# A change to a kernel

A Trainium2 kernel in raw Bass. Each change is traced through the code before it is run; then its result is given, and at the end why.

## The inputs

From the reference program:

~~~python
kernel_name = 'mk_recurrent_d1_jaxref_r4_ee35cf'
_drawn_inputs = setup_inputs
def setup_inputs(seed: int=0):
    np.random.seed(seed)
    _w = jnp.asarray
    def _L0_attn_setup():
        import jax, jax.numpy as jnp
        import numpy as np
        N_HEADS = 16
        ROPE_BASE = 10000.0
        def _rope(x):
            B, L, H, Dh = x.shape
            half = Dh // 2
            inv_freq = 1.0 / ROPE_BASE ** (jnp.arange(0, half, dtype=jnp.float32) / half)
            ang = jnp.arange(L, dtype=jnp.float32)[:, None] * inv_freq[None, :]
            cos = jnp.concatenate([jnp.cos(ang), jnp.cos(ang)], axis=-1).astype(x.dtype)
            sin = jnp.concatenate([jnp.sin(ang), jnp.sin(ang)], axis=-1).astype(x.dtype)
            cos = cos[None, :, None, :]
            sin = sin[None, :, None, :]
            x1, x2 = (x[..., :half], x[..., half:])
            rot = jnp.concatenate([-x2, x1], axis=-1)
            return x * cos + rot * sin
        key = jax.random.key(seed)
        k1, k2, k3 = jax.random.split(key, 3)
        B, L, D = (2, 512, 256)
        x = jax.random.normal(k1, (B, L, D), dtype=jnp.float32)
        w_qkv = jax.random.normal(k2, (3 * D, D), dtype=jnp.float32) * D ** (-0.5)
        w_out = jax.random.normal(k3, (D, D), dtype=jnp.float32) * D ** (-0.5)
        return {'x': x, 'w_qkv': w_qkv, 'w_out': w_out}
    _L0_attn_in = _L0_attn_setup()
    def _L0_ffn_setup():
        import jax, jax.numpy as jnp
        import numpy as np
        B, S, H, E, D = (4, 1024, 256, 8, 64)
        key = jax.random.key(seed)
        k0, k1, k2, k3, k4 = jax.random.split(key, 5)
        scale_h = 1.0 / np.sqrt(H)
        scale_d = 1.0 / np.sqrt(D)
        return {'x': jax.random.normal(k0, (B, S, H), dtype=jnp.float32), 'gate_w': jax.random.normal(k1, (E, H), dtype=jnp.float32) * scale_h, 'wg': jax.random.normal(k2, (E, H, D), dtype=jnp.float32) * scale_h, 'wu': jax.random.normal(k3, (E, H, D), dtype=jnp.float32) * scale_h, 'wd': jax.random.normal(k4, (E, D, H), dtype=jnp.float32) * scale_d}
    _L0_ffn_in = _L0_ffn_setup()
    _d = {'L0_attn_x': _L0_attn_in['x'], 'L0_attn_w_qkv': _L0_attn_in['w_qkv'], 'L0_attn_w_out': _L0_attn_in['w_out'], 'L0_ffn_gate_w': _L0_ffn_in['gate_w'], 'L0_ffn_wg': _L0_ffn_in['wg'], 'L0_ffn_wu': _L0_ffn_in['wu'], 'L0_ffn_wd': _L0_ffn_in['wd']}
    _x0 = _d['L0_attn_x']
    _d['L0_attn_x'] = jax.random.normal(jax.random.fold_in(jax.random.key(seed), 1), (2, 2048, 256), dtype=_x0.dtype)
    del _x0
    return _d
def setup_inputs(seed=0):
    import zlib
    import numpy as np
    out = dict(_drawn_inputs(seed))
    spreads = {}
    factors = {}
    for name, (base, spread) in spreads.items():
        noise = np.random.default_rng([zlib.crc32(name.encode()), seed]).standard_normal(out[name].shape)
        drawn = base * np.exp(spread * noise) if base else spread * noise
        out[name] = jnp.asarray(drawn.astype(out[name].dtype))
    for name, factor in factors.items():
        out[name] = (out[name] * factor).astype(out[name].dtype)
    return out
~~~

## The kernel

This version passes the check below. Parts that the changes do not touch are left out, as marked.

~~~python
import concourse.bass as bass
from concourse import mybir
from contextlib import ExitStack
def layer_kernel(nc, x_in, w_in, wout_in, wg_in, wu_in, wd_in, rope_in, ident_in, rank_in, out):
    F32, BF16, F32R = mybir.dt.float32, mybir.dt.bfloat16, mybir.dt.float32r
    ALU, ACT, AX = mybir.AluOpType, mybir.ActivationFunctionType, mybir.AxisListType
    B, L, D = 2, 2048, 256
    H, DH = 16, 16
    E, DE = 8, 64
    P = 128
    NT = B * L // P
    GT = 4
    NG = NT // GT
    W = GT * P
    KC = D // P
    KB = L // P
    XCUT = (0, GT, 2 * GT, 4 * GT, NT)
    LAG = 2
    EARLY = KB + 4
    NF = NT + E - 1
    ZR = 3
    FG = 3
    XR = 3
    SC = 14
    FB = 2
    QK = 2 * D
    VG = D + E
    NPART = 2
    KR = 3 * DH
    KS = KR + NPART
    ABASE = 64
    HM = 2 * KC
    NM = NPART * HM
    NH = B * H
    QT = L // W
    SCALE = DH ** -0.5
    EPS = 1e-5
    NC = B * KC
    NR = 4
    CP = NH // 2 // NC
    LOADS = 4
    CUTS = 4
    NBB = 3
    PVB = 3
    AB = 4
    AHEAD = KB + 5
    x_v = x_in.rearrange("b (t p) d -> p (b t) d", p=P)
    out_v = out.rearrange("b (t p) d -> p (b t) d", p=P)
    ctx = ExitStack()
    with ctx:
        def sb(name, shape, dt=F32):
            return ctx.enter_context(nc.sbuf_tensor(name, shape, dt))
        def sem(name):
            return ctx.enter_context(nc.semaphore(name))
        parts_d = nc.dram_tensor("parts_d", (NPART, 2, B * D, L), F32, kind="Internal").ap()
        onum_d = nc.dram_tensor("onum_d", (B * D, L), F32, kind="Internal").ap()
        orec_d = nc.dram_tensor("orec_d", (NH, L), F32, kind="Internal").ap()
        xs_d = nc.dram_tensor("xs_d", (NF * P, D), F32, kind="Internal").ap()
        ys_d = nc.dram_tensor("ys_d", (NF * P, D), F32, kind="Internal").ap()
        x_sb = sb("x_sb", [P, NT, D])
        v_sb = sb("v_sb", [P, NT, D])
        gate = sb("gate", [P, NT, D])
        rope = sb("rope", [P, NT, 3 * DH // 2])
        ident = sb("ident", [P, P])
        before_b = sb("before_b", [P, P], BF16)
        ones_b = sb("ones_b", [P, P], BF16)
        rank = sb("rank", [P, E])
        mean = sb("mean", [P, NT])
        rstd = sb("rstd", [P, NT])
        qs = [sb(f"qs{i}", [P, L]) for i in range(2)]
        ks = [sb(f"ks{i}", [P, L]) for i in range(2)]
        ARENA = 18800
        arena = sb("arena", [P, ARENA])
        at = [0]
        def cut(shape, dt=F32):
            n = 1
            for s in shape:
                n *= s
            words = n * (2 if dt == BF16 else 4) // 4
            flat = arena[:, at[0]:at[0] + words]
            at[0] += words
            assert at[0] <= ARENA
            if dt == BF16:
                flat = flat.bitcast(BF16)
            if len(shape) == 1:
                return flat
            names = "abcd"[:len(shape)]
            return flat.rearrange(f"p ({' '.join(names)}) -> p {' '.join(names)}", **dict(zip(names, shape)))
        w_sb = cut([KC, QK + VG])
        xnT = [cut([KC, W]) for _ in range(2)]
        qk_s = [cut([QK]) for _ in range(GT)]
        setup_at = at[0]
        stats = cut([NT, 6])
        tmp = cut([4, NT])
        at[0] = setup_at
        ra = [cut([QK]) for _ in range(2)]
        rb = [cut([QK]) for _ in range(2)]
        rq = [cut([QK]) for _ in range(2)]
        logits = cut([NT, E])
        GROUPS_END = at[0]
        at[0] = 0
        onum = cut([NC, L])
        orec = cut([L])
        HEADS_AT = at[0]
        assert HEADS_AT >= GROUPS_END
        at[0] = 0
# ... lines 107 to 116 left out
        at[0] = HEADS_AT
# ... lines 118 to 126 left out
        after_prob, at[0] = at[0], res_at
        res = [cut([2, D]) for _ in range(NR)]
        assert at[0] <= after_prob
        at[0] = after_prob
# ... lines 131 to 134 left out
        after_zeros, at[0] = at[0], zeros_at
# ... lines 136 to 143 left out
        at[0] = after_zeros
# ... lines 145 to 153 left out
        ps = ctx.enter_context(nc.psum_tensor("ps", [P, 8, 512], F32))
        def bank_b(i):
            return ps[:, i, :].bitcast(BF16)
        x_loaded = [sem(f"x_loaded{i}") for i in range(len(XCUT) - 1)]
        first_loaded = sem("first_loaded")
        weights_loaded = sem("weights_loaded")
        stats_done = sem("stats_done")
        dve_step = sem("dve_step")
        var_ready = sem("var_ready")
        std_ready = sem("std_ready")
        centered = sem("centered")
        xn_ready = sem("xn_ready")
        xt_done = sem("xt_done")
        xt_out = sem("xt_out")
        qkv_done = sem("qkv_done")
        qkv_out = sem("qkv_out")
        rotated = sem("rotated")
# ... lines 171 to 201 left out
        first_ones = sem("first_ones")
# ... lines 203 to 224 left out
        PSTORES = 16 * NPART * 2
        NW = 2
        NP = NH // 2
        BUSES = [[len(range((i - s) % NBB, KB * QT, NBB)) for i in range(NBB)] for s in range(2)]
        PAIR_BUSES = [BUSES[0][i] + BUSES[1][i] for i in range(NBB)]
        NB2 = KB // 2
        ENDT = KB // 2
        SETUP_STEPS = 14
        from_one = [*pv_done, *exp_done, *o_out, *o_stored, *a_reduced, *spread_in, *rec_stored]
        counters_set = sem("counters_set")
        def past(n):
            return n + 1
        def b_bank(s, kb, c):
            return (kb * QT + c + s) % NBB
        def b_before(pi, s, kb, c):
            bank = b_bank(s, kb, c)
            return pi * PAIR_BUSES[bank] + (s * BUSES[0][bank] + (kb * QT + c) // NBB)
        block = ctx.enter_context(nc.Block())
        def stack_loads(eng, head, qstack, kstack, base, done):
            rows = bass.ds(head * DH, DH)
            eng.dma_start(qstack[base:base + 2 * DH, :],
                          parts_d[0, 0, rows, :].unsqueeze(0).to_broadcast([2, DH, L])).then_inc(done, 16)
            eng.dma_start(qstack[base + 2 * DH:base + 3 * DH, :], parts_d[1, 0, rows, :]).then_inc(done, 16)
            eng.dma_start(kstack[base:base + 2 * DH, :], parts_d[:, 1, rows, :]).then_inc(done, 16)
            eng.dma_start(kstack[base + 2 * DH:base + 3 * DH, :], parts_d[0, 1, rows, :]).then_inc(done, 16)
        @block.sync
        def _(sp):
            for i, (lo, hi) in enumerate(zip(XCUT, XCUT[1:])):
                sp.dma_start(x_sb[:, lo:hi, :], x_v[:, lo:hi, :]).then_inc(x_loaded[i], 16)
            sp.wait_ge(counters_set, 1)
            def clear_rows(i):
                sp.wait_ge(pads_zeroed, 1)
                sp.dma_start(xs_d[i * ZR * P:(i + 1) * ZR * P, :].rearrange("(p z) d -> p z d", z=ZR),
                             zeros).then_inc(rows_zeroed, 16)
            for p in range(NT // 2):
                b, t = divmod(p, KB // 2)
                sp.wait_ge(pt_out, 2 * p + 2)
                for m in range(NPART * 2):
                    a, qk = divmod(m, 2)
                    sp.dma_start(parts_d[a, qk, b * D:(b + 1) * D, t * 2 * P:(t + 1) * 2 * P].rearrange(
                        "(c p) t -> p c t", p=P),
                        pst[p % 2][:, m * KC:(m + 1) * KC, :]).then_inc(parts_stored[p % 2], 16)
                if p == NT // 4 - 1:
                    for i in range(2):
                        sp.wait_ge(parts_stored[i], PSTORES * NT // 8)
                    sp.wait_ge(first_ones, 2)
                    stack_loads(sp, 0, qs[0], ks[0], ABASE, a_loaded[0])
                if p == NT // 4:
                    stack_loads(sp, 0, qs[0], ks[0], 0, loaded[0])
                if p == NT // 4 + 1:
                    stack_loads(sp, 1, qs[1], ks[1], ABASE, a_loaded[1])
                if p == NT // 4 + 2:
                    stack_loads(sp, 1, qs[1], ks[1], 0, loaded[1])
                if p < NF // ZR:
                    clear_rows(p)
            def load_a(head, s):
                stack_loads(sp, head, qs[s], ks[s], ABASE, a_loaded[s])
            def load(head, s):
                stack_loads(sp, head, qs[s], ks[s], 0, loaded[s])
            def shift(head, s):
                sp.wait_ge(mrow_ready, head + 1)
                for q in range(4):
                    sp.dma_start(qs[s][KR:KS, :].rearrange("a (t q i) -> a t q i", q=4, i=32)[:, :, q, :],
                                 mrow[32 * q:32 * (q + 1), :]).then_inc(shift_loaded[s], 16)
            def store_sums(head, s, pi):
                sp.wait_ge(o_out[s], past(pi + 1))
                sp.wait_ge(rec_stored[s], past(pi * 16))
                sp.dma_start(spread[s], osb[s][0:P:32, :]).then_inc(spread_in[s], 16)
                for c in range(QT):
                    sp.dma_start(onum_d[bass.ds(head * DH, DH), c * W:(c + 1) * W],
                                 osb[s][32 * c + 1:32 * c + 1 + DH, :]).then_inc(o_stored[s], 16)
            def store_inverse(head, s, pi):
                sp.wait_ge(rec_ready[s], pi + 1 + s)
                sp.dma_start(orec_d[bass.ds(head, 1), :].rearrange("h (c t) -> (h c) t", t=L // P),
                             spread[s]).then_inc(rec_stored[s], 16)
            def load_chunk(m, p0, p1):
                rows = slice(p0 * 2 * DH, p1 * 2 * DH)
                heads = slice((m * CP + p0) * 2, (m * CP + p1) * 2)
                if m:
                    sp.wait_ge(chunk_weighed, m)
                for s in range(2):
                    sp.wait_ge(o_stored[s], past(16 * QT * (m * CP + p1)))
                sp.dma_start(onum[rows, m, :], onum_d[m * P + rows.start:m * P + rows.stop, :]).then_inc(chunk_loaded, 16)
                for s in range(2):
                    sp.wait_ge(rec_stored[s], past(16 * (m * CP + p1)))
                src = orec_d[heads, :].unsqueeze(1).to_broadcast([(p1 - p0) * 2, DH, L])
                sp.dma_start(orec[rows, :], src).then_inc(chunk_loaded, 16)
            shift(0, 0)
            for i in range(2):
# ... lines 314 to 316 left out
            def load_sorted(g):
                if g >= XR:
                    sp.wait_ge(xs_turned, (g - XR + 1) * FG)
                sp.dma_start(xs[g % XR], xs_d[g * FG * P:(g + 1) * FG * P, :].rearrange(
                    "(z p) d -> p z d", p=P)).then_inc(xs_loaded[g % XR], 16)
            def store_sorted(g):
                sp.wait_ge(y_out, (g + 1) * FG)
                sp.dma_start(ys_d[g * FG * P:(g + 1) * FG * P, :].rearrange("(z p) d -> p z d", p=P),
                             ysb[g % XR]).then_inc(y_stored[g % XR], 16)
            def load_experts():
                sp.wait_ge(won_ready, 1)
                for k in range(KC):
                    for i, src in enumerate((wg_in, wu_in)):
                        sp.dma_start(wgu[:, k, :, i * DE:(i + 1) * DE],
                                     src[:, k, :].rearrange("p (e f) -> p e f", f=DE)).then_inc(expert_weights, 16)
                for i in range(2):
                    sp.dma_start(wd2[0:DE, :, :].rearrange("p (c i) d -> p c i d", i=2)[:, :, i, :],
                                 wd_in[i * DE:(i + 1) * DE, :, :]).then_inc(expert_weights, 16)
            def experts():
                sp.wait_ge(rows_sorted, 16 * NT)
                for g in range(XR):
                    load_sorted(g)
                for g in range(NF // FG):
                    if XR <= g + XR - 1 < NF // FG:
                        load_sorted(g + XR - 1)
                    store_sorted(g)
# ... lines 343 to 362 left out
            for m in range(NC):
# ... lines 364 to 366 left out
                if m == 0:
                    for i in range(XR):
                        sp.wait_ge(y_stored[i], 16 * len(range(i, NF // FG, XR)))
                if not peeled:
                    load_chunk(m, 0, CP)
# ... lines 372 to 376 left out
        def _(act):
            for dst, src in ((ident[:], ident_in), (w_sb, w_in)):
                act.dma_start(dst, src).then_inc(first_loaded, 16)
            for dst, src in ((rope[:], rope_in), (rank[:], rank_in)):
                act.dma_start(dst, src).then_inc(weights_loaded, 16)
            act.dma_start(wo_sb, wout_in).then_inc(wo_loaded, 16)
            act.wait_ge(counters_set, 1)
            act.wait_ge(var_ready, 1)
            nc.scalar.activation(tmp[:, 3, 0:GT], tmp[:, 2, 0:GT], ACT.Sqrt).then_inc(std_ready, 1)
            def xt_copy(n, i):
                act.wait_ge(xt_done, n * 2 + (i + 1))
                if n > 1:
                    act.wait_ge(qkv_done, (n - 1) * GT)
                nc.scalar.copy(xnT[n % 2][:, :, i * 2 * P:(i + 1) * 2 * P],
                               ps[:, 4, :].rearrange("p (k t) -> p k t", k=KC)).then_inc(xt_out, 1)
            def qkv_copy(t):
                o = 2 * (t % 2)
                act.wait_ge(qkv_done, t + 1)
                if t >= GT:
                    act.wait_ge(rotated, t - GT + 1)
                nc.scalar.copy(qk_s[t % GT], ps[:, o, :])
                nc.scalar.copy(v_sb[:, t:t + 1, :], ps[:, o + 1, 0:D].unsqueeze(1))
                nc.scalar.copy(logits[:, t, :], ps[:, o + 1, D:VG]).then_inc(qkv_out, 1)
            def high_part(t):
                p, half = divmod(t, 2)
                act.wait_ge(pt_done, t + 1)
                if p >= 2 and half == 0:
                    act.wait_ge(parts_stored[p % 2], p // 2 * PSTORES)
                nc.scalar.copy(pst[p % 2][:, 0:HM, half * P:(half + 1) * P].bitcast(F32R),
                               ps[:, 5, :].rearrange("p (m t) -> p m t", m=HM)).then_inc(hi_out, 1)
            xt_copy(0, 0)
            xt_copy(0, 1)
            act.wait_ge(var_ready, 2)
            nc.scalar.activation(tmp[:, 3, GT:NT], tmp[:, 2, GT:NT], ACT.Sqrt).then_inc(std_ready, 1)
            for t in range(NT):
                n, j = divmod(t, GT)
                qkv_copy(t)
                if j < 2 and n + 1 < NG:
                    xt_copy(n + 1, j)
                if t >= LAG:
                    high_part(t - LAG)
            for t in range(NT - LAG, NT):
                high_part(t)
            act.wait_ge(counts_done, 1)
            nc.scalar.copy(counts, ps[:, 0, 0:2 * E]).then_inc(counts_out, 1)
            for i in range(2):
                act.wait_ge(parts_stored[i], PSTORES * NT // 4)
            def turned_out(i):
                act.wait_ge(xs_turned, i + 1)
                nc.scalar.copy(xsT[i % 2], ps[:, AB, 0:D].rearrange("p (k t) -> p k t", k=KC)).then_inc(xs_out, 1)
            def experts():
                turned_out(0)
                for i in range(NF + 2):
                    if i < NF:
                        act.wait_ge(hid_done, i + 1)
                        if i >= 2:
                            act.wait_ge(inter_ready, i - 1)
                        nc.scalar.activation(hr[i % 2], ps[:, AB + 1, 0:DE], ACT.Relu).then_inc(relu_done, 1)
                    if i + 1 < NF:
                        turned_out(i + 1)
                    if i >= 2:
                        act.wait_ge(y_done, i - 1)
                        g, z = divmod(i - 2, FG)
                        if g >= XR and z == 0:
                            act.wait_ge(y_stored[g % XR], g // XR * 16)
                        nc.scalar.activation(ysb[g % XR][:, z, :], ps[:, AB + 3, 0:D], ACT.Silu).then_inc(y_out, 1)
                act.wait_ge(xs_out, NF)
                nc.scalar.activation(xsT[0][:, 0, 0:1], xsT[0][:, 0, 0:1], ACT.Exp)
            def sums_out(s, pi):
                act.wait_ge(pv_done[1], past(pi * KB + (s + 1) * NB2))
                act.wait_ge(spread_in[s], past(pi * 16))
                act.wait_ge(o_stored[s], past(pi * (16 * QT)))
                nc.scalar.copy(osb[s], ps[:, PVB, :]).then_inc(o_out[s], 1)
            def exps(pi, s, first):
                for kb in range(KB):
                    act.wait_ge(pv_done[kb % 2], past(pi * KB + (s * NB2 + kb // 2)))
                    for c in range(QT):
                        bank = b_bank(s, kb, c)
                        act.wait_ge(scored[bank], b_before(pi, s, kb, c) + 1)
                        nc.scalar.activation(prob[kb % 2][:, c * W:(c + 1) * W], ps[:, bank, :], ACT.Exp,
                                             scale=SCALE).then_inc(exp_done[bank], 1)
                        if kb == 0 and c == 2 and not first:
                            sums_out(1 - s, pi - 1 + s)
# ... lines 460 to 469 left out
            for b in range(B):
                for i in range(ENDT):
                    n = b * ENDT + i
                    act.wait_ge(res_ready[n % NR], n // NR + 1)
                    act.dma_start(out_v[:, 2 * n:2 * n + 2, :], res[n % NR]).then_inc(res_stored[n % NR], 16)
            for i in range(NR):
                act.wait_ge(res_stored[i], 16 * B * ENDT // NR)
        @block.vector
        def _(dve):
            base, count = [0], [0]
            def link(ins, wait=True):
                count[0] += 1
                ins.then_inc(dve_step, 1)
                if wait:
                    dve.wait_ge(dve_step, base[0] + count[0])
            def moments(k, pieces):
                ts = slice(XCUT[pieces[0]], XCUT[pieces[-1] + 1])
                for i in pieces:
                    dve.wait_ge(x_loaded[i], 16)
                    for t in range(XCUT[i], XCUT[i + 1]):
                        nc.vector.bn_stats(stats[:, t, :], x_sb[:, t, :]).then_inc(stats_done, 1)
                dve.wait_ge(stats_done, ts.stop)
                link(nc.vector.tensor_tensor(mean[:, ts], stats[:, ts, 1], stats[:, ts, 4], ALU.add))
                link(nc.vector.tensor_scalar(mean[:, ts], mean[:, ts], 0.5, None, ALU.mult))
                link(nc.vector.tensor_tensor(tmp[:, 0, ts], stats[:, ts, 1], stats[:, ts, 4], ALU.subtract))
                link(nc.vector.tensor_tensor(tmp[:, 0, ts], tmp[:, 0, ts], tmp[:, 0, ts], ALU.mult))
                link(nc.vector.tensor_tensor(tmp[:, 1, ts], stats[:, ts, 2], stats[:, ts, 5], ALU.add))
                link(nc.vector.tensor_scalar(tmp[:, 1, ts], tmp[:, 1, ts], 1.0 / D, EPS, ALU.mult, ALU.add))
                nc.vector.scalar_tensor_tensor(out=tmp[:, 2, ts], in0=tmp[:, 0, ts], scalar=0.25, in1=tmp[:, 1, ts],
                                               op0=ALU.mult, op1=ALU.add).then_inc(var_ready, 1)
                dve.wait_ge(std_ready, k + 1)
                link(nc.vector.reciprocal(rstd[:, ts], tmp[:, 3, ts]))
            dve.wait_ge(counters_set, 1)
            for i in range(2):
                nc.vector.memset(ks[i][32:64, :], -1.0).then_inc(first_ones, 1)
            dve.wait_ge(first_loaded, 16 * 2)
            moments(0, (0,))
            for j in range(GT):
                ins = nc.vector.tensor_scalar(gate[:, j, :], x_sb[:, j, :], mean[:, j:j + 1], rstd[:, j:j + 1],
                                              ALU.subtract, ALU.mult)
            ins.then_inc(xn_ready, 1)
            moments(1, (1, 2, 3))
            dve.wait_ge(weights_loaded, 16 * NW)
            def rotate(t):
                tab = rope[:, t:t + 1, :]
                hd = DH // 2
                dve.wait_ge(qkv_out, t + 1)
                q2 = qk_s[t % GT].rearrange("p (h d) -> p h d", d=hd)
                q4 = qk_s[t % GT].rearrange("p (h a d) -> p h a d", a=2, d=hd)
                u4 = ra[t % 2].rearrange("p (h d) -> p h d", d=hd)
                b4 = rb[t % 2].rearrange("p (h a d) -> p h a d", a=2, d=hd)
                if t >= 2:
                    dve.wait_ge(rope_done, t - 1)
                nc.vector.tensor_tensor(u4, q2, tab[:, :, 0:hd].to_broadcast([P, 2 * QK // DH, hd]), ALU.mult)
                nc.vector.tensor_tensor(b4[:, :, 0, :], q4[:, :, 1, :],
                                        tab[:, :, 2 * hd:3 * hd].to_broadcast([P, QK // DH, hd]), ALU.mult)
                nc.vector.tensor_tensor(b4[:, :, 1, :], q4[:, :, 0, :],
                                        tab[:, :, hd:2 * hd].to_broadcast([P, QK // DH, hd]), ALU.mult).then_inc(rotated, 1)
            def low_part(t):
                dve.wait_ge(hi_out, t + 1)
                p, half = divmod(t, 2)
                here = slice(half * P, (half + 1) * P)
                nc.vector.tensor_tensor(pst[p % 2][:, HM:NM, here].bitcast(F32R),
                                        ps[:, 5, :].rearrange("p (m t) -> p m t", m=HM),
                                        pst[p % 2][:, 0:HM, here], ALU.subtract).then_inc(pt_out, 1)
            def reduce_early(t, u):
                dve.wait_ge(a_scored[u], t + 1)
                nc.vector.tensor_reduce(most[0][:, t, u:u + 1], ps[:, 6:8, :], AX.XY, ALU.max).then_inc(a_reduced[u], 1)
            assert count[0] == SETUP_STEPS
            for t in range(NT):
                if t >= EARLY:
                    reduce_early(t - EARLY, 0)
                rotate(t)
                if t >= EARLY:
                    reduce_early(t - EARLY, 1)
                if t >= LAG:
                    low_part(t - LAG)
            for t in range(NT - LAG, NT):
                low_part(t)
            nc.vector.memset(spread[1], 1.0)
            def reduce(t, head_slot, tile, u):
                dve.wait_ge(a_scored[u], t + 1)
                nc.vector.tensor_reduce(most[head_slot][:, tile, u:u + 1], ps[:, AB + 2 * u:AB + 2 + 2 * u, :], AX.XY,
                                        ALU.max).then_inc(a_reduced[u], 1)
            def cut_maxima(k, head, head_slot, slot_before=None, uses=None):
                if k == 0:
                    for u in range(2):
                        dve.wait_ge(a_reduced[u], past(head * KB + KB))
                    link(nc.vector.tensor_reduce(best_m, most[head_slot], AX.X, ALU.max), wait=False)
                else:
                    dve.wait_ge(dve_step, base[0] + count[0])
                if k == 1:
                    link(nc.vector.tensor_copy(mpart[:, 0:KB].bitcast(F32R), best_m), wait=False)
# ... lines 563 to 569 left out
            routed = [0]
            def route(ins):
                routed[0] += 1
                ins.then_inc(route_step, 1)
                dve.wait_ge(route_step, routed[0])
            def choose():
                full = [P, NT, E]
                dve.wait_ge(rows_zeroed, 16 * (NF // ZR))
                route(nc.vector.tensor_reduce(best_l, logits, AX.X, ALU.max))
                route(nc.vector.tensor_tensor(hit, logits, best_l.unsqueeze(2).to_broadcast(full), ALU.is_equal))
                route(nc.vector.tensor_tensor(hit, hit, rank[:].unsqueeze(1).to_broadcast(full), ALU.mult))
                route(nc.vector.tensor_reduce(best_l, hit, AX.X, ALU.max))
                nc.vector.tensor_tensor(won, hit, best_l.unsqueeze(2).to_broadcast(full), ALU.is_equal).then_inc(won_ready, 1)
                nc.vector.memset(ends[0][:, 0:E], 0.0)
                route(nc.vector.memset(ends[1][:, 0:E], 0.0))
# ... lines 585 to 599 left out
                route(nc.vector.tensor_tensor(past_end, tile_no.unsqueeze(2).to_broadcast([P, NF, E]),
                                              end.unsqueeze(1).to_broadcast([P, NF, E]), ALU.is_ge))
                route(nc.vector.tensor_reduce(expert_f, past_end, AX.X, ALU.add))
                route(nc.vector.tensor_scalar(expert_f, expert_f, float(E - 1), None, ALU.min))
                nc.vector.tensor_copy(expert, expert_f).then_inc(expert_ready, 1)
            choose()
            for t in range(NT - EARLY, KB):
                for u in range(2):
                    reduce(t, 0, t, u)
            base[0], count[0] = SETUP_STEPS, 0
            for k in range(CUTS):
                cut_maxima(k, 0, 0)
            for t in range(KB, AHEAD):
# ... lines 613 to 615 left out
            def invert(s, n):
                dve.wait_ge(spread_in[s], past(n * 16))
                nc.vector.reciprocal(spread[s], spread[s]).then_inc(rec_ready[s], 1)
# ... lines 619 to 630 left out
            def pair(pi, last_pair):
                for s in range(2):
                    for kb in range(KB):
                        step(pi, last_pair, s, kb)
            def experts():
                for i in range(NF + 1):
                    if i < NF:
                        dve.wait_ge(relu_done, i + 1)
                        nc.vector.tensor_tensor(hu[i % 2], hr[i % 2], ps[:, AB + 1, DE:2 * DE], ALU.mult).then_inc(hu_ready, 1)
                        dve.wait_ge(hu_ready, i + 1)
                        if i == 0:
# ... lines 642 to 644 left out
                        nc.vector.tensor_tensor(inter[i % 2][:, 0:DE], hu[i % 2], hr[i % 2],
                                                ALU.mult).then_inc(inter_ready, 1)
                    if i >= 1:
                        dve.wait_ge(inter_turned, i)
# ... lines 649 to 665 left out
            for b in range(B):
                for i in range(ENDT):
                    n = b * ENDT + i
                    if n == ENDT - 2:
                        dve.wait_ge(chunk_loaded, 16 * 2 * (NC + 1))
                        for t in range(QT):
                            sl = onum[:, NC - 1, t * W:(t + 1) * W]
                            nc.vector.tensor_tensor(sl, sl, orec[:, t * W:(t + 1) * W], ALU.mult).then_inc(normed, 1)
                    if n == 0:
                        dve.wait_ge(gate_ready, 16 * NT)
# ... lines 676 to 683 left out
        def _(pool):
            for counter in from_one:
                pool.sem_inc(counter, 1)
            pool.sem_inc(counters_set, 1)
            def step(ins):
                done[0] += 1
                ins.then_inc(pool_step, 1)
                pool.wait_ge(pool_step, done[0])
            done = [0]
            TT = nc.gpsimd.tensor_tensor
# ... lines 694 to 697 left out
            nc.gpsimd.iota(tile_no, [[1, NF]], base=0, channel_multiplier=0, allow_small_or_imprecise_dtypes=True)
            for i in range(2):
                nc.gpsimd.memset(held[i][:, 0:KB, :], 0.0)
            for s in range(2):
                ins = nc.gpsimd.memset(vst[s], 1.0)
            ins.then_inc(consts_ready, 1)
            pool.wait_ge(dve_step, SETUP_STEPS)
            def normal(n):
                tiles = slice(n * GT, (n + 1) * GT)
                TT(gate[:, tiles, :], x_sb[:, tiles, :], mean[:, tiles].unsqueeze(2).to_broadcast([P, GT, D]),
                   ALU.subtract).then_inc(centered, 1)
                pool.wait_ge(centered, n)
                TT(gate[:, tiles, :], gate[:, tiles, :], rstd[:, tiles].unsqueeze(2).to_broadcast([P, GT, D]),
                   ALU.mult).then_inc(xn_ready, 1)
            def add_turned(t):
                pool.wait_ge(rotated, t + 1)
                if t >= 2:
                    pool.wait_ge(pt_done, t - 1)
                TT(rq[t % 2], ra[t % 2], rb[t % 2], ALU.add).then_inc(rope_done, 1)
            normal(1)
            normal(2)
            for t in range(NT):
                add_turned(t)
                n, j = divmod(t, GT)
                if j == 2 and n + 3 < NG:
                    normal(n + 3)
            def route():
                pool.wait_ge(won_ready, 1)
                d, i = 1, 0
                while d < NT:
                    if d == 1:
                        step(nc.gpsimd.tensor_copy(held[1][:, KB:, :], won))
                        i = 1
                    a, b = held[i], held[1 - i]
                    step(TT(b[:, KB:, :], a[:, KB:, :], a[:, KB - d:KB - d + NT, :], ALU.add))
                    i, d = 1 - i, 2 * d
                so_far = held[i]
                nc.gpsimd.tensor_copy(own_b, so_far[:, KB + NT - 1, :]).then_inc(own_ready, 1)
                return so_far
            def place(so_far):
                pool.wait_ge(off_ready, 1)
                full = [P, NT, E]
                step(TT(hit, so_far[:, KB:, :], off.unsqueeze(1).to_broadcast(full), ALU.add))
                step(TT(hit, hit, won, ALU.mult))
                for n in (4, 2):
                    step(TT(hit[:, :, 0:n], hit[:, :, 0:n], hit[:, :, n:2 * n], ALU.add))
                step(TT(pos_f.unsqueeze(2), hit[:, :, 0:1], hit[:, :, 1:2], ALU.add))
                step(nc.gpsimd.tensor_copy(pos, pos_f))
                pool.wait_ge(rows_zeroed, 16 * (NF // ZR))
                pool.wait_ge(xn_ready, NG)
            def scatter(lo, hi):
                for t in range(lo, hi):
                    if t:
                        pool.wait_ge(rows_sorted, 16 * t)
                    nc.gpsimd.indirect_dma_start(xs_d, bass.IndirectOffsetOnAxis(ap=pos[:, t:t + 1], axis=0),
                                                 gate[:, t, :], None).then_inc(rows_sorted, 16)
            def collect(lo, hi):
                if lo == 0:
                    for i in range(XR):
                        pool.wait_ge(y_stored[i], 16 * len(range(i, NF // FG, XR)))
                    pool.wait_ge(rows_sorted, 16 * NT)
                for t in range(lo, hi):
                    if t:
                        pool.wait_ge(gate_ready, 16 * t)
                    nc.gpsimd.indirect_dma_start(gate[:, t, :], None, ys_d,
                                                 bass.IndirectOffsetOnAxis(ap=pos[:, t:t + 1], axis=0)).then_inc(gate_ready, 16)
            def stage(b, j, s, pi):
                pool.wait_ge(o_out[s], past(pi))
                h = j * 2 + s
                pool.wait_ge(consts_ready, 1)
                nc.gpsimd.tensor_copy(vst[s][:, :, 1:1 + DH],
                                      v_sb[:, b * KB:(b + 1) * KB, bass.ds(h * DH, DH)]).then_inc(v_staged[s], 1)
            def weigh(m):
                pool.wait_ge(chunk_loaded, 16 * 2 * (m + 1))
                nc.gpsimd.tensor_tensor(onum[:, m, :], onum[:, m, :], orec, ALU.mult).then_inc(chunk_weighed, 1)
# ... lines 773 to 804 left out
        def _(pe):
            pe.wait_ge(counters_set, 1)
            pe.wait_ge(first_loaded, 16 * 2)
            def turn_x(n, i):
                pe.wait_ge(xn_ready, n + 1)
                if n or i:
                    pe.wait_ge(xt_out, n * 2 + i)
                for j in range(2 * i, 2 * i + 2):
                    for k in range(KC):
                        last = nc.tensor.transpose(ps[:, 4, (2 * k + j % 2) * P:(2 * k + j % 2 + 1) * P],
                                                   gate[:, n * GT + j, k * P:(k + 1) * P], ident[:])
                last.then_inc(xt_done, 1)
            def qkv(t):
# ... lines 818 to 828 left out
                last.then_inc(qkv_done, 1)
            def turn_q(t):
                pe.wait_ge(rope_done, t + 1)
                if t:
                    pe.wait_ge(pt_out, t)
                for q in range(HM):
                    last = nc.tensor.transpose(ps[:, 5, q * P:(q + 1) * P], rq[t % 2][:, q * P:(q + 1) * P], ident[:])
                last.then_inc(pt_done, 1)
            def score_early(t, u):
                if u:
                    pe.wait_ge(a_reduced[0], past(t + 1))
                elif t:
                    pe.wait_ge(a_reduced[1], past(t))
                else:
                    pe.wait_ge(a_loaded[0], 16 * LOADS)
                for h in range(2):
                    last = nc.tensor.matmul(ps[:, 6 + h, :], qs[0][ABASE:ABASE + KR, t * P:(t + 1) * P].bitcast(F32R),
                                            ks[0][ABASE:ABASE + KR, (2 * u + h) * W:(2 * u + h + 1) * W].bitcast(F32R),
                                            start=True, stop=True)
                last.then_inc(a_scored[u], 1)
# ... lines 849 to 855 left out
                if j < 2 and n + 1 < NG:
                    turn_x(n + 1, j)
                if t >= LAG:
                    turn_q(t - LAG)
                if t >= EARLY:
                    score_early(t - EARLY, 1)
            for t in range(NT - LAG, NT):
                turn_q(t)
            def score_a(t, head_slot, tile, c):
                u, half = divmod(c, 2)
                if half == 0:
                    pe.wait_ge(a_reduced[u], past(t))
                ins = nc.tensor.matmul(ps[:, AB + c, :], qs[head_slot][ABASE:ABASE + KR, tile * P:(tile + 1) * P].bitcast(F32R),
                                       ks[head_slot][ABASE:ABASE + KR, c * W:(c + 1) * W].bitcast(F32R), start=True, stop=True)
                if half:
                    ins.then_inc(a_scored[u], 1)
            def score(pi, s, kb, c):
                bank = b_bank(s, kb, c)
                pe.wait_ge(exp_done[bank], past(b_before(pi, s, kb, c)))
                nc.tensor.matmul(ps[:, bank, :], ks[s][0:KS, kb * P:(kb + 1) * P].bitcast(F32R),
                                 qs[s][0:KS, c * W:(c + 1) * W].bitcast(F32R), start=True, stop=True).then_inc(scored[bank], 1)
            def weigh_values(pi, s, kb):
                if kb == 0:
                    pe.wait_ge(v_staged[s], pi + 1)
                    pe.wait_ge(o_out[1 - s], past(pi + s))
                for c in range(1, QT):
                    pe.wait_ge(exp_done[b_bank(s, kb, c)], past(b_before(pi, s, kb, c) + 1))
                for c in range(QT):
                    last = nc.tensor.matmul(ps[32 * c:32 * (c + 1), PVB, :], vst[s][:, kb, :],
                                            prob[kb % 2][:, c * W:(c + 1) * W],
                                            start=(kb == 0), stop=(kb == KB - 1))
                last.then_inc(pv_done[kb % 2], 1)
            pe.wait_ge(pt_out, NT)
            pe.wait_ge(qkv_out, NT)
            for t in range(NT - EARLY, AHEAD):
                if t == KB:
                    pe.wait_ge(a_loaded[1], 16 * LOADS)
                for c in range(QT):
                    score_a(t, t // KB, t % KB, c)
            pe.wait_ge(own_ready, 1)
            nc.tensor.matmul(ps[:, 0, 0:E], before_b[:], own_b, start=True, stop=True)
            nc.tensor.matmul(ps[:, 0, E:2 * E], ones_b[:], own_b, start=True, stop=True).then_inc(counts_done, 1)
            pe.wait_ge(counts_out, 1)
            pe.wait_ge(loaded[0], 16 * LOADS)
            pe.wait_ge(shift_loaded[0], 64)
            for c in range(QT - 1):
                score(0, 0, 0, c)
            def pair(pi, last_pair):
                for s in range(2):
                    for kb in range(KB):
# ... lines 906 to 911 left out
                        if with_a and ahead % KB == 0:
                            pe.wait_ge(a_loaded[a_slot], (pi + 2) * (16 * LOADS))
                        for c in range(QT):
                            if c == 0:
                                score(pi, s, kb, QT - 1)
                            elif with_b:
                                if c == 1 and kb == KB - 1:
                                    pe.wait_ge(loaded[b_slot], (pi + 1 + s) * (16 * LOADS))
                                    pe.wait_ge(shift_loaded[b_slot], (pi + 1 + s) * 64)
                                score(b_pi, b_slot, (kb + 1) % KB, c - 1)
# ... lines 922 to 924 left out
            def turn_sorted(i):
                g, z = divmod(i, FG)
                if z == 0:
                    pe.wait_ge(xs_loaded[g % XR], (g // XR + 1) * 16)
                if i:
                    pe.wait_ge(xs_out, i)
                for k in range(KC):
                    last = nc.tensor.transpose(ps[:, AB, k * P:(k + 1) * P], xs[g % XR][:, z, k * P:(k + 1) * P], ident[:])
                last.then_inc(xs_turned, 1)
# ... lines 934 to 994 left out
def kernel(L0_attn_x, L0_attn_w_qkv, L0_attn_w_out, L0_ffn_gate_w, L0_ffn_wg, L0_ffn_wu, L0_ffn_wd):
# ... lines 996 to 999 left out
    def rows(a):
        return np.ascontiguousarray(a.reshape(-1, 128, a.shape[-1]).transpose(1, 0, 2))
# ... lines 1002 to 1007 left out
    arrays = {
# ... lines 1009 to 1014 left out
        "rope": np.tile(rows(table), (1, x.shape[0], 1)),
        "ident": np.eye(128, dtype=np.float32),
        "rank": np.tile(np.arange(e, 0, -1, dtype=np.float32), (128, 1)),
# ... lines 1018 to 1020 left out
    for name, a in arrays.items():
        feed[f"in_{name}"] = a
        args.append(nc.dram_tensor(f"in_{name}", a.shape, mybir.dt.from_np(a.dtype), kind="ExternalInput").ap())
    args.append(nc.dram_tensor("out", x.shape, mybir.dt.float32, kind="ExternalOutput").ap())
# ... lines 1025 to 1028 left out
~~~

## The check

Each version is built for the chip and then run in the instruction-level simulator with its race detector on. The run must end, and the outputs must be finite and agree with the reference within bounds. A version can fail by a data race, a semaphore race, a deadlock, NaN or inf, wrong values, a read of memory that it has not written, or a refusal by the build. The simulator fills memory that was never written with NaN and refuses most reads of bytes that still belong to an earlier tile.

## Change 1, to the kernel above

~~~diff
--- before.py
+++ after.py
@@ -38,7 +38,7 @@
     NC = B * KC
     NR = 4
     CP = NH // 2 // NC
-    LOADS = 4
+    LOADS = 6
     CUTS = 4
     NBB = 3
     PVB = 3
@@ -67,6 +67,7 @@
         rank = sb("rank", [P, E])
         mean = sb("mean", [P, NT])
         rstd = sb("rstd", [P, NT])
+        shift_x = sb("shift_x", [P, NT])
         qs = [sb(f"qs{i}", [P, L]) for i in range(2)]
         ks = [sb(f"ks{i}", [P, L]) for i in range(2)]
         ARENA = 18800
@@ -89,10 +90,8 @@
         w_sb = cut([KC, QK + VG])
         xnT = [cut([KC, W]) for _ in range(2)]
         qk_s = [cut([QK]) for _ in range(GT)]
-        setup_at = at[0]
         stats = cut([NT, 6])
         tmp = cut([4, NT])
-        at[0] = setup_at
         ra = [cut([QK]) for _ in range(2)]
         rb = [cut([QK]) for _ in range(2)]
         rq = [cut([QK]) for _ in range(2)]
@@ -161,7 +160,7 @@
         dve_step = sem("dve_step")
         var_ready = sem("var_ready")
         std_ready = sem("std_ready")
-        centered = sem("centered")
+        norm_ready = sem("norm_ready")
         xn_ready = sem("xn_ready")
         xt_done = sem("xt_done")
         xt_out = sem("xt_out")
@@ -229,7 +228,7 @@
         PAIR_BUSES = [BUSES[0][i] + BUSES[1][i] for i in range(NBB)]
         NB2 = KB // 2
         ENDT = KB // 2
-        SETUP_STEPS = 14
+        SETUP_STEPS = 7 * (len(XCUT) - 1)
         from_one = [*pv_done, *exp_done, *o_out, *o_stored, *a_reduced, *spread_in, *rec_stored]
         counters_set = sem("counters_set")
         def past(n):
@@ -242,11 +241,10 @@
         block = ctx.enter_context(nc.Block())
         def stack_loads(eng, head, qstack, kstack, base, done):
             rows = bass.ds(head * DH, DH)
-            eng.dma_start(qstack[base:base + 2 * DH, :],
-                          parts_d[0, 0, rows, :].unsqueeze(0).to_broadcast([2, DH, L])).then_inc(done, 16)
-            eng.dma_start(qstack[base + 2 * DH:base + 3 * DH, :], parts_d[1, 0, rows, :]).then_inc(done, 16)
-            eng.dma_start(kstack[base:base + 2 * DH, :], parts_d[:, 1, rows, :]).then_inc(done, 16)
-            eng.dma_start(kstack[base + 2 * DH:base + 3 * DH, :], parts_d[0, 1, rows, :]).then_inc(done, 16)
+            for i, (q_part, k_part) in enumerate(((0, 0), (0, 1), (1, 0))):
+                at = base + i * DH
+                eng.dma_start(qstack[at:at + DH, :], parts_d[q_part, 0, rows, :]).then_inc(done, 16)
+                eng.dma_start(kstack[at:at + DH, :], parts_d[k_part, 1, rows, :]).then_inc(done, 16)
         @block.sync
         def _(sp):
             for i, (lo, hi) in enumerate(zip(XCUT, XCUT[1:])):
@@ -264,6 +262,8 @@
                     sp.dma_start(parts_d[a, qk, b * D:(b + 1) * D, t * 2 * P:(t + 1) * 2 * P].rearrange(
                         "(c p) t -> p c t", p=P),
                         pst[p % 2][:, m * KC:(m + 1) * KC, :]).then_inc(parts_stored[p % 2], 16)
+                for i in range(2 * p, min(2 * p + 2, NF // ZR)):
+                    clear_rows(i)
                 if p == NT // 4 - 1:
                     for i in range(2):
                         sp.wait_ge(parts_stored[i], PSTORES * NT // 8)
@@ -275,8 +275,6 @@
                     stack_loads(sp, 1, qs[1], ks[1], ABASE, a_loaded[1])
                 if p == NT // 4 + 2:
                     stack_loads(sp, 1, qs[1], ks[1], 0, loaded[1])
-                if p < NF // ZR:
-                    clear_rows(p)
             def load_a(head, s):
                 stack_loads(sp, head, qs[s], ks[s], ABASE, a_loaded[s])
             def load(head, s):
@@ -380,9 +378,21 @@
             for dst, src in ((rope[:], rope_in), (rank[:], rank_in)):
                 act.dma_start(dst, src).then_inc(weights_loaded, 16)
             act.dma_start(wo_sb, wout_in).then_inc(wo_loaded, 16)
+            def root(k):
+                ts = slice(XCUT[k], XCUT[k + 1])
+                act.wait_ge(var_ready, k + 1)
+                nc.scalar.activation(tmp[:, 3, ts], tmp[:, 2, ts], ACT.Sqrt).then_inc(std_ready, 1)
+            def normal(t):
+                if t % GT == 0:
+                    act.wait_ge(norm_ready, max(k for k in range(len(XCUT) - 1) if XCUT[k] <= t) + 1)
+                ins = nc.scalar.activation(gate[:, t, :], x_sb[:, t, :], ACT.Identity, bias=shift_x[:, t:t + 1],
+                                           scale=rstd[:, t:t + 1])
+                if t % GT == GT - 1:
+                    ins.then_inc(xn_ready, 1)
             act.wait_ge(counters_set, 1)
-            act.wait_ge(var_ready, 1)
-            nc.scalar.activation(tmp[:, 3, 0:GT], tmp[:, 2, 0:GT], ACT.Sqrt).then_inc(std_ready, 1)
+            act.wait_ge(first_ones, 1)
+            nc.scalar.activation(tmp[:, 3, 0:1], ks[0][:, 0:1], ACT.Sqrt, scale=0.0)
+            root(0)
             def xt_copy(n, i):
                 act.wait_ge(xt_done, n * 2 + (i + 1))
                 if n > 1:
@@ -406,17 +416,24 @@
                                ps[:, 5, :].rearrange("p (m t) -> p m t", m=HM)).then_inc(hi_out, 1)
             xt_copy(0, 0)
             xt_copy(0, 1)
-            act.wait_ge(var_ready, 2)
-            nc.scalar.activation(tmp[:, 3, GT:NT], tmp[:, 2, GT:NT], ACT.Sqrt).then_inc(std_ready, 1)
+            root(1)
+            for t in range(GT, 2 * GT):
+                normal(t)
+            root(2)
             for t in range(NT):
                 n, j = divmod(t, GT)
                 qkv_copy(t)
                 if j < 2 and n + 1 < NG:
                     xt_copy(n + 1, j)
+                if t == 2 * GT - 1:
+                    root(3)
+                if t + 2 * GT < NT:
+                    normal(t + 2 * GT)
                 if t >= LAG:
                     high_part(t - LAG)
             for t in range(NT - LAG, NT):
                 high_part(t)
+            nc.scalar.activation(tmp[:, 3, 0:1], tmp[:, 3, 0:1], ACT.Exp, scale=0.0)
             act.wait_ge(counts_done, 1)
             nc.scalar.copy(counts, ps[:, 0, 0:2 * E]).then_inc(counts_out, 1)
             for i in range(2):
@@ -482,12 +499,11 @@
                 ins.then_inc(dve_step, 1)
                 if wait:
                     dve.wait_ge(dve_step, base[0] + count[0])
-            def moments(k, pieces):
-                ts = slice(XCUT[pieces[0]], XCUT[pieces[-1] + 1])
-                for i in pieces:
-                    dve.wait_ge(x_loaded[i], 16)
-                    for t in range(XCUT[i], XCUT[i + 1]):
-                        nc.vector.bn_stats(stats[:, t, :], x_sb[:, t, :]).then_inc(stats_done, 1)
+            def statistics(lo, hi):
+                for t in range(lo, hi):
+                    nc.vector.bn_stats(stats[:, t, :], x_sb[:, t, :]).then_inc(stats_done, 1)
+            def moments(k):
+                ts = slice(XCUT[k], XCUT[k + 1])
                 dve.wait_ge(stats_done, ts.stop)
                 link(nc.vector.tensor_tensor(mean[:, ts], stats[:, ts, 1], stats[:, ts, 4], ALU.add))
                 link(nc.vector.tensor_scalar(mean[:, ts], mean[:, ts], 0.5, None, ALU.mult))
@@ -497,18 +513,30 @@
                 link(nc.vector.tensor_scalar(tmp[:, 1, ts], tmp[:, 1, ts], 1.0 / D, EPS, ALU.mult, ALU.add))
                 nc.vector.scalar_tensor_tensor(out=tmp[:, 2, ts], in0=tmp[:, 0, ts], scalar=0.25, in1=tmp[:, 1, ts],
                                                op0=ALU.mult, op1=ALU.add).then_inc(var_ready, 1)
+            def inverse(k):
+                ts = slice(XCUT[k], XCUT[k + 1])
                 dve.wait_ge(std_ready, k + 1)
                 link(nc.vector.reciprocal(rstd[:, ts], tmp[:, 3, ts]))
+                nc.vector.scalar_tensor_tensor(out=shift_x[:, ts], in0=mean[:, ts], scalar=-1.0, in1=rstd[:, ts],
+                                               op0=ALU.mult, op1=ALU.mult).then_inc(norm_ready, 1)
             dve.wait_ge(counters_set, 1)
             for i in range(2):
                 nc.vector.memset(ks[i][32:64, :], -1.0).then_inc(first_ones, 1)
-            dve.wait_ge(first_loaded, 16 * 2)
-            moments(0, (0,))
-            for j in range(GT):
-                ins = nc.vector.tensor_scalar(gate[:, j, :], x_sb[:, j, :], mean[:, j:j + 1], rstd[:, j:j + 1],
-                                              ALU.subtract, ALU.mult)
-            ins.then_inc(xn_ready, 1)
-            moments(1, (1, 2, 3))
+            for k in range(2):
+                dve.wait_ge(x_loaded[k], 16)
+                statistics(XCUT[k], XCUT[k + 1])
+                moments(k)
+                inverse(k)
+                if k == 0:
+                    for j in range(GT):
+                        ins = nc.vector.tensor_scalar(gate[:, j, :], x_sb[:, j, :], mean[:, j:j + 1], rstd[:, j:j + 1],
+                                                      ALU.subtract, ALU.mult)
+                    ins.then_inc(xn_ready, 1)
+            dve.wait_ge(x_loaded[2], 16)
+            statistics(XCUT[2], XCUT[3])
+            moments(2)
+            inverse(2)
+            dve.wait_ge(x_loaded[3], 16)
             dve.wait_ge(weights_loaded, 16 * NW)
             def rotate(t):
                 tab = rope[:, t:t + 1, :]
@@ -535,7 +563,6 @@
             def reduce_early(t, u):
                 dve.wait_ge(a_scored[u], t + 1)
                 nc.vector.tensor_reduce(most[0][:, t, u:u + 1], ps[:, 6:8, :], AX.XY, ALU.max).then_inc(a_reduced[u], 1)
-            assert count[0] == SETUP_STEPS
             for t in range(NT):
                 if t >= EARLY:
                     reduce_early(t - EARLY, 0)
@@ -544,8 +571,16 @@
                     reduce_early(t - EARLY, 1)
                 if t >= LAG:
                     low_part(t - LAG)
-            for t in range(NT - LAG, NT):
-                low_part(t)
+                if t < 2 * GT:
+                    statistics(XCUT[3] + 2 * t, XCUT[3] + 2 * t + 2)
+                if t == 2 * GT - 1:
+                    moments(3)
+                    inverse(3)
+                    assert count[0] == SETUP_STEPS
+            for t in range(NT, NT + LAG):
+                reduce_early(t - EARLY, 0)
+                low_part(t - LAG)
+                reduce_early(t - EARLY, 1)
             nc.vector.memset(spread[1], 1.0)
             def reduce(t, head_slot, tile, u):
                 dve.wait_ge(a_scored[u], t + 1)
@@ -603,7 +638,7 @@
                 route(nc.vector.tensor_scalar(expert_f, expert_f, float(E - 1), None, ALU.min))
                 nc.vector.tensor_copy(expert, expert_f).then_inc(expert_ready, 1)
             choose()
-            for t in range(NT - EARLY, KB):
+            for t in range(NT + LAG - EARLY, KB):
                 for u in range(2):
                     reduce(t, 0, t, u)
             base[0], count[0] = SETUP_STEPS, 0
@@ -701,26 +736,13 @@
             for s in range(2):
                 ins = nc.gpsimd.memset(vst[s], 1.0)
             ins.then_inc(consts_ready, 1)
-            pool.wait_ge(dve_step, SETUP_STEPS)
-            def normal(n):
-                tiles = slice(n * GT, (n + 1) * GT)
-                TT(gate[:, tiles, :], x_sb[:, tiles, :], mean[:, tiles].unsqueeze(2).to_broadcast([P, GT, D]),
-                   ALU.subtract).then_inc(centered, 1)
-                pool.wait_ge(centered, n)
-                TT(gate[:, tiles, :], gate[:, tiles, :], rstd[:, tiles].unsqueeze(2).to_broadcast([P, GT, D]),
-                   ALU.mult).then_inc(xn_ready, 1)
             def add_turned(t):
                 pool.wait_ge(rotated, t + 1)
                 if t >= 2:
                     pool.wait_ge(pt_done, t - 1)
                 TT(rq[t % 2], ra[t % 2], rb[t % 2], ALU.add).then_inc(rope_done, 1)
-            normal(1)
-            normal(2)
             for t in range(NT):
                 add_turned(t)
-                n, j = divmod(t, GT)
-                if j == 2 and n + 3 < NG:
-                    normal(n + 3)
             def route():
                 pool.wait_ge(won_ready, 1)
                 d, i = 1, 0
@@ -859,8 +881,10 @@
                     turn_q(t - LAG)
                 if t >= EARLY:
                     score_early(t - EARLY, 1)
-            for t in range(NT - LAG, NT):
-                turn_q(t)
+            for t in range(NT, NT + LAG):
+                score_early(t - EARLY, 0)
+                turn_q(t - LAG)
+                score_early(t - EARLY, 1)
             def score_a(t, head_slot, tile, c):
                 u, half = divmod(c, 2)
                 if half == 0:
@@ -887,7 +911,7 @@
                 last.then_inc(pv_done[kb % 2], 1)
             pe.wait_ge(pt_out, NT)
             pe.wait_ge(qkv_out, NT)
-            for t in range(NT - EARLY, AHEAD):
+            for t in range(NT + LAG - EARLY, AHEAD):
                 if t == KB:
                     pe.wait_ge(a_loaded[1], 16 * LOADS)
                 for c in range(QT):
~~~

### Trace

1. Hunks in order.
- LOADS goes from 4 to 6, and stack_loads issues six single-part DMAs.
- shift_x [128, 32] is new. stats and tmp no longer share arena words with ra/rb.
- Semaphore centered becomes norm_ready. SETUP_STEPS goes from 14 to 7*4 = 28.
- SP: clear_rows is called two per trip, earlier in the trip.
- ACT: root(k), normal(t), a dummy Sqrt reading ks[0][:, 0:1], and a dummy Exp on tmp[:, 3, 0:1].
- DVE: statistics/moments/inverse are split in four pieces, and piece 3 moves into the tile loop. The early reduces run for LAG more tiles.
- Pool loses normal. PE gains score_early for t = 32, 33. The later ranges start at NT + LAG - EARLY = 14.

2. stack_loads. The old q rows held parts 0, 0, 1 and the k rows 0, 1, 0. The new pairs (0,0), (0,1), (1,0) give the same rows at base, base+16 and base+32. Six DMAs add 96, and the waits use 16 * LOADS = 96.

3. Space. w_sb takes 1552 words, xnT ends at 3600, qk_s at 5648, stats at 5840, tmp at 5968, ra/rb/rq at 9040 and logits at 9296. HEADS_AT is 4*2048 + 2048 = 10240, so its assert holds. Printed SBUF tensors in bytes per partition: 3*32768 + 3072 + 512 + 2*256 + 32 + 3*128 + 4*8192 + 75200 = 210784. The limit is about 208 KiB, so the printed tensors fit. Unprinted allocations cannot be added.

4. clear_rows. NF = 39, so there are 13 clears. p = 0 issues 0 and 1, p = 3 issues 6 and 7, and p = 6 issues only 12. The total of 13*16 matches the rows_zeroed wait.

5. Early scores. At t = 32 PE does score_early(12,0), turn_q(30), score_early(12,1). DVE does reduce_early(12,0), low_part(30), reduce_early(12,1). At t = 33 the index is 13, and both engines resume at 14. The orders agree.

6. xn_ready has two incrementing engines. Could ACT's increment meet PE's wait for 1? ACT first runs xt_copy(0,0), which waits xt_done, which PE raises only after xn_ready reached 1 from DVE. The increments are ordered. Seven ACT groups plus one make NG = 8.

7. The dummy Sqrt. The added lines are `act.wait_ge(first_ones, 1)` and `nc.scalar.activation(tmp[:, 3, 0:1], ks[0][:, 0:1], ACT.Sqrt, scale=0.0)`. The input spans all 128 partitions of column 0. Who wrote them? The producer behind first_ones is `nc.vector.memset(ks[i][32:64, :], -1.0)`, which covers partitions 32 to 63 only. Partitions 64 to 111 come from stack_loads with base ABASE at SP trip p = NT // 4 - 1 = 7, and 0 to 47 at p = 8. Both come after stored parts, long after this point. Partitions 112 to 127 have no printed writer. Pool lines 694 to 697 are left out, but ACT waits on no Pool semaphore beyond counters_set, raised before them, so a memset there would not be ordered with this read.
So 96 of 128 partitions are read unwritten, holding NaN. The Trainium skill gives ACTIVATE as func(scale * in + bias), and NaN times zero stays NaN, so scale=0.0 does not hide it. root(0) later overwrites the column, so the value need not reach an output, but the read itself is of never-written memory.

8. root(3) against the tile loop. Setup first: DVE raises var_ready to 3 in moments(0), (1), (2); ACT runs root(0), root(1), normal(4..7) on norm_ready 2, root(2). These pair in order.
ACT trip t = 0: qkv_copy(0), xt_copy(1,0), normal(8) waiting norm_ready 3, which inverse(2) supplies. Trip t = 6 ends with high_part(4), so hi_out is 5. Trip t = 7: qkv_copy(7), then `if t == 2 * GT - 1: root(3)`, which waits var_ready 4, and only afterwards high_part(5).
DVE trip t = 7: rotate(7), then low_part(5) with `dve.wait_ge(hi_out, t + 1)`, that is 6, then statistics(30, 32), then moments(3), whose last instruction is the fourth var_ready increment.
ACT waits for var_ready 4 before producing hi_out 6; DVE waits for hi_out 6 before producing var_ready 4. Could another increment serve? hi_out is incremented only in high_part, var_ready only in moments. The cycle holds on every schedule.

9. Dummy Exp and reuse. It writes tmp word 5936 after the last high_part. inverse(0)'s read of that word is ordered before it through norm_ready. What later overlays that word is in lines left out, so no finding rests on it.

10. Removed Pool normal. Its wait on dve_step goes with it; rstd and shift_x are now read on ACT behind norm_ready. The reciprocal is linked and waited before shift_x is computed, so norm_ready covers both. norm_ready rises once per piece, to 4, and normal(16) would need 4. The bias and scale operands are [128,1] pointers, which ACTIVATE takes.

11. Weighing. Two faults are certain: the ACT/DVE cycle at t = 7 and the read of unwritten ks[0] partitions. The read comes first by far: it is ACT's first compute instruction, before any moments result is used, while the cycle needs eight tiles of progress. With never-written bytes filled with NaN and such a read counted as a failure, the forecast is that the run stops at the dummy Sqrt. Were that read tolerated, the run would hang at t = 7.

Verdict before the run: it reads memory that it has not written, or goes out of bounds (chance of passing: 3 in 100).

### Result

The version read memory that it had not written, or went out of bounds.

~~~text
RuntimeError: Attempt to read data for sbuf tensor ks0 (id: 19) accessed memory that's partially uninitialized
~~~

## Trying a fix

Step 7 names this fault: sbuf tensor ks0 is partially uninitialized when the dummy Sqrt reads ks[0][:, 0:1]. Its operands need only memset partitions 32 to 63. Step 8's cycle needs root(3) after high_part(5). The dummy Exp, unordered before choose, belongs before the last hi_out increments.

~~~diff
--- before.py
+++ after.py
@@ -392,5 +392,5 @@
             act.wait_ge(counters_set, 1)
             act.wait_ge(first_ones, 1)
-            nc.scalar.activation(tmp[:, 3, 0:1], ks[0][:, 0:1], ACT.Sqrt, scale=0.0)
+            nc.scalar.activation(tmp[32:64, 3, 0:1], ks[0][32:64, 0:1], ACT.Sqrt, scale=0.0)
             root(0)
             def xt_copy(n, i):
@@ -426,13 +426,13 @@
                 if j < 2 and n + 1 < NG:
                     xt_copy(n + 1, j)
-                if t == 2 * GT - 1:
-                    root(3)
                 if t + 2 * GT < NT:
                     normal(t + 2 * GT)
                 if t >= LAG:
                     high_part(t - LAG)
+                if t == 2 * GT - 1:
+                    root(3)
+            nc.scalar.activation(tmp[:, 3, 0:1], tmp[:, 3, 0:1], ACT.Exp, scale=0.0)
             for t in range(NT - LAG, NT):
                 high_part(t)
-            nc.scalar.activation(tmp[:, 3, 0:1], tmp[:, 3, 0:1], ACT.Exp, scale=0.0)
             act.wait_ge(counts_done, 1)
             nc.scalar.copy(counts, ps[:, 0, 0:2 * E]).then_inc(counts_out, 1)
~~~

The Sqrt now reads only bytes that the first memset wrote. At t = 7, high_part(5) supplies hi_out 6 before root(3) waits for var_ready 4, and normal(16) still follows root(3). The early Exp is ordered before choose through hi_out. Setup counts stay at 28 and space is unchanged. The remaining risk is a race or overlay in left-out lines that the first stop hid; a pass is more likely than not. Chance of passing: 83 in 100.

The patched version failed with a data race.

~~~text
RaceCondition: Single-core race (core 0)
WRITE(arena) without proper synchronization with prior op WRITE(arena) which is Activation instruction #6, but this WRITE is only synchronized with Activation instructions through #0.
Prior Instruction I-1247 : ACT Activation wait:S[first_ones]>=1 out=[dt.float32@arena_set+607536:[[18800, 32], [1, 1]]] in=[dt.float32@ks0_set+65536:[[2048, 32], [1, 1]], 0, 0, 0] func=ActivationFunctionType.Sqrt 
Current Instruction I-1249 : ACT Activation wait:S[var_ready]>=1 out=[dt.float32@arena_set+5936:[[18800, 128], [1, 4]]] in=[dt.float32@arena_set+5904:[[18800, 128], [1, 4]], 0, 1, 0] func=ActivationFunctionType.Sqrt  update:S[std_ready]++1
~~~

### A second try, on top of the first

The uninitialized read is gone; the first try's patch fell short because it kept a destination that another fault already marked. Instruction I-1247, the dummy Sqrt, writes arena partitions 32 to 63 at word 5936: 607536 = 32 * 18800 + 5936, which is tmp[32:64, 3, 0:1]. I-1249, root(0), writes words 5936 to 5939 on all 128 partitions. Its wait for var_ready 1 depends only on DVE work that never waits for the dummy, so it is synchronized with Activation instructions through #0, not #6. Issue order on ACT does not order these two writes for the detector. The change's dummy line set this off. A repair can take a destination whose next writer waits for ACT. shift_x column 0 is one: inverse(0) writes it after std_ready 1, which root(0) raises behind the dummy. The dummy Exp already follows norm_ready.

~~~diff
--- before.py
+++ after.py
@@ -392,5 +392,5 @@
             act.wait_ge(counters_set, 1)
             act.wait_ge(first_ones, 1)
-            nc.scalar.activation(tmp[32:64, 3, 0:1], ks[0][32:64, 0:1], ACT.Sqrt, scale=0.0)
+            nc.scalar.activation(shift_x[32:64, 0:1], ks[0][32:64, 0:1], ACT.Sqrt, scale=0.0)
             root(0)
             def xt_copy(n, i):
~~~

root(0) no longer meets an earlier write to its bytes. The next writer of shift_x[:, 0:1] is DVE behind std_ready, whose increment comes from a later ACT instruction, so the dummy is covered. No count or space changes. Columns 0 to 3 of shift_x are not read by normal, which starts at tile 4. The risk left is a later race that this stop hid, in the moved tail or in left-out lines. Chance of passing: 85 in 100.

The patched version passed the check.

The run confirms the three edits together; nothing was run on a chip, and no run tested the moves of `root(3)` or the dummy Exp alone. The patch cures the faults and keeps the change. `root(3)` runs one `high_part` later; the Exp's move rests on left-out overlay lines. The second try's "another fault already marked" is false: neither step 7 nor step 9 found a fault in the write.

## Why change 1 failed

The read falls to the checker's rule that an activation's float32 operand may not be read from never-written bytes; a zero scale does not excuse such an operand. The passing kernel had no such instruction.

The second fault lay in the write. The detector asks for a chain of waits or an explicit drain between two ACT writes of the same bytes. Nothing in `root(0)`'s wait comes from the dummy, since `moments(0)` needs no ACT result. Writing column 0 of `shift_x` supplies the chain: DVE overwrites it in `inverse(0)` after `root(0)`'s increment. Before the change, the first Sqrt was also the first ACT write of `tmp`.

On a chip this read alone would likely be harmless (not run): the result goes to `tmp[:, 3, 0:1]`, which `root(0)` overwrites on the same engine before `std_ready` rises, and the Trainium skill describes ScalarE's queue as strict FIFO.

The trace in hindsight. Step 7 decided the first result, and its count of 96 partitions holds for the printed writers; the message says only that the bytes were partially uninitialized. It passed over the overwrite by `root(0)` because the value is not used; the detector still asked for an order between the two writes, a fault missing from step 11's two. Step 8's cycle also stands in the printed code. No run shows that hang, since the read stopped the first run and both patched versions put `high_part(5)` before `root(3)`. The pass settles step 6's `xn_ready` question and step 10's operands as far as the simulator goes. Step 3's total covers the printed tensors only, as it says. Step 9 is partly false in placing the later overlay in left-out lines: the printed `onum = cut([NC, L])` starts at word 0 and covers words 0 to 8191, 5936 among them. Which tile first writes that word after the Exp does rest on left-out lines.

To carry over. When a warm-up activation that exists only for its side effect is added, compare its operand's partition range with the range its awaited writer fills, and give its discarded result a destination that nothing writes later, or whose next write is ordered behind it by a chain of waits or an explicit drain; neither a zero scale on a float32 operand nor issue order on ACT satisfies this checker.
